# A change to a kernel

A Trainium2 kernel in raw Bass. Each change is traced through the code before it is run; then its result is given, and at the end why.

## The inputs

From the reference program:

~~~python
kernel_name = 'mk_decoder_postln_d4_seqx_r8_cb5e9e'
~~~

The reference program's inputs, by name, type and shape:

~~~text
x: float32 [32, 128, 128]
ctx_768: float32 [32, 77, 96]
mask_BxS_bf1: bool [32, 128]
mask_BxS2_bf1: bool [32, 77]
L0_attn_W_Q: float32 [32, 128, 32]
L0_attn_W_K: float32 [32, 128, 32]
L0_attn_W_V: float32 [256, 128, 1]
L0_attn_W_O: float32 [256, 1, 128]
L0_attn_b_Q: float32 [32, 32]
L0_attn_b_K: float32 [32, 32]
L0_attn_b_V: float32 [256, 1]
L0_attn_virtual_k: float32 [16, 32, 32]
L0_attn_virtual_v: float32 [16, 256, 1]
L0_xattn_Wq: float32 [128, 512]
L0_xattn_Wk: float32 [96, 512]
L0_xattn_Wv: float32 [96, 512]
L0_xattn_Wo: float32 [512, 128]
L0_xattn_bo: float32 [128]
L0_ffn_norm_scale: float32 [128]
L0_ffn_gate_w: float32 [128, 8]
L0_ffn_gate_b: float32 [8]
L0_ffn_mlp1_w: float32 [8, 128, 512]
L0_ffn_mlp1_b: float32 [8, 512]
L0_ffn_mlp2_w: float32 [8, 256, 128]
L0_ffn_mlp2_b: float32 [8, 128]
L1_attn_Wq: float32 [128, 128]
L1_attn_bq: float32 [128]
L1_attn_Wk: float32 [128, 128]
L1_attn_bk: float32 [128]
L1_attn_Wv: float32 [128, 128]
L1_attn_bv: float32 [128]
L1_attn_Wo: float32 [128, 128]
L1_attn_bo: float32 [128]
L1_xattn_w_q: float32 [128, 128]
L1_xattn_b_q: float32 [128]
L1_xattn_w_k: float32 [96, 128]
L1_xattn_b_k: float32 [128]
L1_xattn_w_v: float32 [96, 128]
L1_xattn_b_v: float32 [128]
L1_xattn_w_o: float32 [128, 128]
L1_xattn_b_o: float32 [128]
L1_ffn_router_w: float32 [128, 8]
L1_ffn_w1: float32 [8, 128, 128]
L1_ffn_w2: float32 [8, 128, 128]
L1_ffn_shared_gate_up: float32 [128, 256]
L1_ffn_shared_down: float32 [128, 128]
L1_ffn_shared_gate_w: float32 [128, 1]
L2_attn_Wq: float32 [128, 1024]
L2_attn_Wk: float32 [128, 1024]
L2_attn_Wv: float32 [128, 1024]
L2_attn_Wg: float32 [128, 1024]
L2_attn_bg: float32 [1024]
L2_attn_Wo: float32 [1024, 128]
L2_attn_ln1_w: float32 [128]
L2_attn_ln1_b: float32 [128]
L2_attn_ln2_w: float32 [128]
L2_attn_ln2_b: float32 [128]
L2_attn_W1: float32 [128, 512]
L2_attn_b1: float32 [512]
L2_attn_W2: float32 [512, 128]
L2_attn_b2: float32 [128]
L2_xattn_Wq: float32 [128, 128]
L2_xattn_Wk: float32 [96, 128]
L2_xattn_Wv: float32 [96, 128]
L2_xattn_W_film_in: float32 [128, 256]
L2_xattn_b_film_in: float32 [256]
L2_xattn_W_film_out: float32 [128, 256]
L2_xattn_b_film_out: float32 [256]
L2_xattn_g_norm_in: float32 [128]
L2_xattn_b_norm_in: float32 [128]
L2_xattn_g_norm_out: float32 [128]
L2_xattn_b_norm_out: float32 [128]
L2_xattn_g_ffn: float32 [128]
L2_xattn_b_ffn: float32 [128]
L2_xattn_W1: float32 [128, 512]
L2_xattn_b1: float32 [512]
L2_xattn_W2: float32 [512, 128]
L2_xattn_b2: float32 [128]
L2_xattn_log_dt: float32 [128]
L2_xattn_A_re: float32 [128, 64]
L2_xattn_A_im: float32 [128, 64]
L2_xattn_C_re: float32 [128, 64]
L2_xattn_C_im: float32 [128, 64]
L2_xattn_D_skip: float32 [128]
L2_xattn_mod_gate: float32 []
L2_ffn_Wg: float32 [128, 8]
L2_ffn_W1: float32 [8, 128, 512]
L2_ffn_b1: float32 [8, 512]
L2_ffn_W2: float32 [8, 512, 128]
L2_ffn_b2: float32 [8, 128]
L3_attn_Wq: float32 [128, 128]
L3_attn_bq: float32 [128]
L3_attn_Wk: float32 [128, 128]
L3_attn_bk: float32 [128]
L3_attn_Wv: float32 [128, 128]
L3_attn_bv: float32 [128]
L3_xattn_Wq: float32 [128, 128]
L3_xattn_bq: float32 [128]
L3_xattn_Wk: float32 [128, 96]
L3_xattn_bk: float32 [128]
L3_xattn_Wv: float32 [128, 96]
L3_xattn_bv: float32 [128]
L3_xattn_Wo: float32 [128, 128]
L3_xattn_bo: float32 [128]
L3_ffn_scale: float32 [128]
L3_ffn_centroids: float32 [8, 128]
L3_ffn_up_w: float32 [8, 128, 512]
L3_ffn_down_w: float32 [8, 256, 128]
~~~

## The kernel

This version passes the check below. Parts that the changes do not touch are left out, as marked.

~~~python
import math
from collections import namedtuple
from contextlib import ExitStack, contextmanager
import concourse.bass as bass
from concourse import mybir
ACT = mybir.ActivationFunctionType
ALU = mybir.AluOpType
AXX = mybir.AxisListType.X
F32 = mybir.dt.float32
U8 = mybir.dt.uint8
BF16 = mybir.dt.bfloat16
B_ALL = 32
P = 128
NB = 8
# ... lines 15 to 22 left out
def sublayer(nc, names):
    with ExitStack() as ctx:
# ... lines 25 to 33 left out
        for v in nums[1:] + [None]:
            if v is None or v != prev + 1:
                nc.gpsimd.sem_clear(range(first, prev + 1))
# ... lines 37 to 54 left out
def dve_ln_apply(nc, dve, E, s, k, src, dst, scale=None, shift=None):
# ... lines 56 to 70 left out
def dve_layernorm(nc, dve, E, s, k, src, dst, scale=None, shift=None):
# ... lines 72 to 75 left out
def act_layernorm(nc, act, E, s, k):
    act.wait_ge(s.ln_var, k + 1)
    nc.scalar.activation(E.ln_std[k % 8][:], E.ln_mv[k % 8][:, :, 1], ACT.Sqrt,
                         bias=E.eps5[:]).then_inc(s.ln_std, 1)
def act_rstd(nc, act, E, s, k):
    act.wait_ge(s.ln_var, k + 1)
    nc.scalar.activation(E.ln_std[k % 8][:], E.ln_mv[k % 8][:, :, 1], ACT.Ln, bias=E.eps5[:]).then_inc(s.ln_std, 1)
# ... lines 83 to 104 left out
    E.x_all = t("x_res", [P, B_ALL, P]); E.ctx_all = t("ctx_T", [DC, B_ALL, L])
    E.vmask_all = t("vmask8", [P, B_ALL, L], U8); E.tmask_all = t("tmask8", [P, B_ALL], U8)
    E.act_warm = t("act_warm", [P, 1])
    E.ln_stats = [t(f"ln_stats{i}", [P, GB, 6]) for i in range(8)]
    E.ln_mv = [t(f"ln_mv{i}", [P, GB, 2]) for i in range(8)]
    E.ln_std = [t(f"ln_std{i}", [P, GB]) for i in range(8)]
    E.ln_rstd = [t(f"ln_rstd{i}", [P, GB]) for i in range(8)]
    E.ps = ctx.enter_context(nc.psum_tensor("banks", [P, 8, 512], F32))
    def scratch(c):
        return lambda n, s: c.enter_context(nc.sbuf_tensor(f"{n}_{nc.next_id()}", s, F32))
    E.scratch = scratch
def l0_attn(nc, E):
    W, PS = E.w, E.ps
    NB = B_ALL
    H, D, DV, VK = 32, 32, 8, 16
    K = P + VK
    BV = H * 32
    SHIFT = [p if p % 16 >= 8 else p + 8 for p in range(32)]
    NJ = H * D // P
# ... lines 124 to 132 left out
    FIRST = ["X", "K0", "Q0", "V", "K1", "Q1", "K2", "Q2", "K3", "Q3"]
    def due(n):
        return [(item, n // NPR + 1) for item in TAKE[n % NPR]] if n // NPR + 1 < NP else []
    with sublayer(nc, "cst vkc one xt_ps xt kq_ps raw flip0 flip1 cosm sinm rot v_ps v s_ps mx sub_a sub ex pt_ps pt z_ps shuf lnz rz zt o_ps res" + LN) as (s, ctx):
# ... lines 137 to 175 left out
        with nc.Block() as block:
# ... lines 177 to 279 left out
            def _(act):
                nc.scalar.preload_act_table_set(EXP_LN)
                def take(item, p):
# ... lines 283 to 298 left out
                    bias = W.bq if a else W.bk
                    for jj in range(2):
                        ins = nc.scalar.activation(RAW[:, q % 2, a, jj, :], bank[:, jj * PTOK:(jj + 1) * PTOK], ACT.Identity,
                                                   bias=bias[:, 2 * r + jj:2 * r + jj + 1])
# ... lines 303 to 355 left out
            def _(dve):
# ... lines 357 to 394 left out
                def spread(m):
                    dve.wait_ge(s.z_ps, 2 * m + 2)
                    nc.vector.stream_shuffle(RZ[:, m % 2], z_of(m), SHIFT).then_inc(s.shuf, 1)
# ... lines 398 to 425 left out
def l0_xattn(nc, E, prefetch=()):
    W, PS = E.w, E.ps
    H, D = 8, 64
    NJ = H * D // P
# ... lines 430 to 433 left out
    with sublayer(nc, "xt_ps xt u_ps ua ud vz pz rb s_ps mx sub ex sm rz nm pt_ps pt zt_ps zt o_ps res w_ld" + LN) as (s, ctx):
# ... lines 435 to 449 left out
        def done(eng, u):
            if u % 2 == 0:
                eng.wait_ge(s.ua, u // 2 + 1)
            else:
                eng.wait_ge(s.ud, u // 2 + 1)
# ... lines 455 to 605 left out
def moe(nc, E, kind, prefetch=(), store=None):
    W, PS = E.w, E.ps
    NB = B_ALL
# ... lines 609 to 615 left out
    NPAIR = NG // 2
# ... lines 617 to 628 left out
        gp, k = divmod(u, S)
# ... lines 630 to 642 left out
    with sublayer(nc, "rm_stats rm_var rm_m2 rm_ms rm_std rm_rstd tn two xt_ps xt cn cn_ps cn_row lg_ps lg lgz m8 m8m rep sel sub ex "
# ... lines 644 to 679 left out
        with nc.Block() as block:
            @block.tensor
            def _(pe):
# ... lines 683 to 738 left out
                def down(u):
# ... lines 740 to 752 left out
                    if kind == "silu":
                        w2 = [W.sd[:] if e == NE else W.w2[:, e, :]]
                    else:
                        w2 = [W.w2[:, e, j, :] for j in range(hb)]
# ... lines 757 to 769 left out
                def bias(gp):
                    for g in (2 * gp, 2 * gp + 1):
                        pe.wait_ge(s.wtT, g + 1)
                        side_free(pe, f"B{g}")
                        for b in range(GB):
                            ins = nc.tensor.matmul(side(f"B{g}")[:, b * P:(b + 1) * P], WTT[:, g % 2, b * P:(b + 1) * P], W.b2, start=True, stop=True)
                        ins.then_inc(s.b2_ps, 1)
# ... lines 777 to 807 left out
            def _(act):
                def root(gp):
                    act.wait_ge(s.rm_ms, gp + 1)
                    nc.scalar.activation(std[:, gp % 2], ms[:, gp % 2], ACT.Ln, bias=eps[:]).then_inc(s.rm_std, 1)
# ... lines 812 to 834 left out
                def final_root(gp):
                    act.wait_ge(s.f_var, gp + 1)
                    nc.scalar.activation(FLV[:], FMV[:, :, 1], ACT.Ln, bias=E.eps5[:]).then_inc(s.f_ln, 1)
# ... lines 838 to 869 left out
                for u, (e, g) in enumerate(units):
                    if u >= 2 and kind in ("gelu", "silu"):
                        act.wait_ge(s.y_ps, u - 1)
                    if kind == "gelu":
                        for j in range(4):
                            act.wait_ge(s.h_ps, first[u] + j + 1)
                            ins = nc.scalar.activation(HT[:, u % 2, j, :], PS[:, (first[u] + j) % 4, :], ACT.Gelu,
                                                       bias=W.b1[:, e, j:j + 1]).then_inc(s.act_done, 1)
# ... lines 878 to 970 left out
            def _(dve):
# ... lines 972 to 1038 left out
                def share(gp):
# ... lines 1040 to 1048 left out
                    nc.vector.tensor_reduce(DEN[:], SX[:] if kind == "swiglu" else EX[:], AXX, ALU.add).then_inc(s.den, 1)
# ... lines 1050 to 1121 left out
                if kind == "swiglu":
                    nc.vector.tensor_copy(b1p[:], W.b1[:, :, 0, :])
                    nc.vector.tensor_scalar(b1lin[:], W.b1[:, :, 1, :], 1.0, None, ALU.add).then_inc(s.b1, 1)
                    dve.wait_ge(s.b1, 1)
# ... lines 1126 to 1172 left out
                dve.wait_ge(s.f_rs, NPAIR)
# ... lines 1174 to 1179 left out
SORTED = 8 * ROWS + 8 * P
ROW = 132
RESULTS = 2 * ROWS + (2 * B_ALL + 8) * P
def routed(nc, E, kind, rows, results, prefetch=(), store=None):
    W, PS = E.w, E.ps
    NB = B_ALL
# ... lines 1186 to 1188 left out
    NPAIR = NB // PB
    rms = kind in ("swiglu", "gated")
    K = 1 if kind == "gated" else 2
    NT = K * NB + NE - 1
    hb = {"swiglu": 2, "gelu": 4, "gated": 2}[kind]
    UP = 4 * P
    B1 = 4 if K == 2 else 0
    FIRST = UP + B1
    STAGED = FIRST + hb * P
    eps = {"swiglu": E.eps5, "gated": E.eps6}.get(kind)
    DOWN_SCALE = 1.0 / SLOPE if kind == "swiglu" else 1.0
    R = E.x
    LD, WB, ST, HELD = 8, 4, 4, 8
    FAR = float(1 << 20)
    copies = {"gated": {"act": (0, STAGED)}, "gelu": {"pool": (0, FIRST), "dve": (FIRST, STAGED)},
              "swiglu": {"act": (0, FIRST), "pool": (FIRST, STAGED)}}[kind]
    with sublayer(nc, "rm_stats rm_var rm_m2 rm_ms rm_std rm_rstd src xt_ps xt cn cn_ps cn_row lg_ps lg m8 m8m rep sel sub ex selx den rden wt "
# ... lines 1206 to 1221 left out
        BASE = sb("BASE", [P, NPAIR + 1, NE]); POS = sb("POS", [P, PB, NE]); IND = sb("IND", [P, PB, NE])
# ... lines 1223 to 1225 left out
        GE = sb("GE", [P, NT, NE]); GS = sb("GS", [P, NT, NE]); EJ = sb("EJ", [P, NT]); RW = sb("RW", [P, NT])
        LIM = sb("LIM", [P, NT]); AWAY = sb("AWAY", [P, NT]); DUMP = sb("DUMP", [P, NT])
        EJI = typed("EJI", [P, NT], mybir.dt.int32); RWI = typed("RWI", [P, NT], mybir.dt.int32)
        XR = sb("XR", [P, LD, ROW]); WR = sb("WR", [P, WB, STAGED]); XC = sb("XC", [P, 2, P]); HT = sb("HT", [P, 2, hb, P])
        T1 = sb("T1", [P, 2, 2, P]); T2 = sb("T2", [P, 2, 2, P]); T3 = sb("T3", [P, 2, 2, P])
        Y = sb("Y", [P, ST, P]); DST = typed("DST", [P, ST], mybir.dt.uint32)
        FST = sb("FST", [P, 2, GB, 6]); FMV = sb("FMV", [P, 2, GB, 2]); FLV = sb("FLV", [P, 2, GB]); FRS = sb("FRS", [P, 2, GB]); FNM = sb("FNM", [P, 2, GB])
        loads = (s.ld0, s.ld1, s.ld2, s.ld3, s.ld4, s.ld5, s.ld6, s.ld7)
        fetched = (s.g0, s.g1, s.g2, s.g3, s.g4, s.g5, s.g6, s.g7)
        stored = E.stored
        def rows_of(g):
            return slice(g * GB, (g + 1) * GB)
        def turn_bank(g):
            return PS[:, g % 2, :]
        def logit_bank(gp):
            return PS[:, 2 + gp % 2, 0:PB * NE]
# ... lines 1242 to 1249 left out
        def held(eng, table, j, top):
            n = min(HELD, NT - j)
            regs = [eng.alloc_register(f"held{nc.next_id()}") for _ in range(n)]
            eng.load(regs, table[0:1, j:j + n])
            return [eng.snap(r, donate=True, min_val=0, max_val=top) for r in regs]
        def expert(e, part):
            return W.wall.rearrange("p e n -> p (e n)")[:, bass.ds(e * STAGED + part[0], part[1] - part[0])]
        def staged(eng, j):
            for who, sem in (("act", s.copy_act), ("pool", s.copy_pool), ("dve", s.copy_dve)):
                if who in copies:
                    eng.wait_ge(sem, j + 1)
        with nc.Block() as block:
            @block.tensor
            def _(pe):
# ... lines 1264 to 1289 left out
                def spread(gp):
                    pe.wait_ge(s.wt, gp + 1)
                    for g in (2 * gp, 2 * gp + 1):
                        if g >= 1:
                            pe.wait_ge(s.wtt, g)
                        for b in range(GB):
                            ins = nc.tensor.transpose(PS[0:NE, 6, b * P:(b + 1) * P], WT[:, gp % 2, (g % 2) * GB + b, :], E.ident)
                        ins.then_inc(s.wt_ps, 1)
                def bias(gp):
                    for g in (2 * gp, 2 * gp + 1):
                        pe.wait_ge(s.wtt, g + 1)
                        if g >= 1:
                            pe.wait_ge(s.base, g)
                        for b in range(GB):
                            ins = nc.tensor.matmul(PS[:, 7, b * P:(b + 1) * P], WTT[:, g % 2, b * P:(b + 1) * P], W.b2, start=True, stop=True)
                        ins.then_inc(s.b2_ps, 1)
# ... lines 1306 to 1334 left out
                pe.wait_ge(s.const, 2)
                for gp in range(NPAIR):
                    if gp + 1 < NPAIR:
                        turn(gp + 1)
# ... lines 1339 to 1347 stand in the diff
                for j in range(NT + 2):
                    if j < NT:
                        turn_rows(j)
                    if 1 <= j <= NT:
# ... lines 1352 to 1354 left out
            @block.sync
            def _(sp):
                for dst, part in prefetch:
                    sp.dma_start(dst, part).then_inc(s.w_ld, 16)
                sp.wait_ge(s.tab, 1)
                at = held(nc.sync, RWI, 0, SORTED - P)
                sp.wait_ge(E.moved, 16 * K * NB)
                for j in range(NT):
                    if j >= LD:
                        sp.wait_ge(s.t_ps, j - LD + 1)
                        sp.wait_ge(s.dst, j - LD + 1)
                        if K == 2:
                            sp.wait_ge(s.y_sb, j - LD + 1)
                    sp.dma_start(XR[:, j % LD, :], rows[bass.ds(at[j % HELD], P), :]).then_inc(loads[j % LD], 16)
                    if (j + 1) % HELD == 0 and j + 1 < NT:
                        at = held(nc.sync, RWI, j + 1, SORTED - P)
                for o in range(ST):
                    sp.wait_ge(stored[o], 16 * len(range(o, NT, ST)))
                took = results[0:K * ROWS].rearrange("(k p t) d -> p k (t d)", k=K, p=P)
                for g in range(NG):
                    sp.dma_start(G[:, g], took[:, :, g * GT:(g + 1) * GT]).then_inc(fetched[g], 16)
                if prefetch:
                    sp.wait_ge(s.w_ld, 16 * len(prefetch))
                if store is not None:
# ... lines 1379 to 1383 left out
            def _(act):
                def root(gp):
                    act.wait_ge(s.rm_ms, gp + 1)
                    nc.scalar.activation(std[:, gp % 2], ms[:, gp % 2], ACT.Ln, bias=eps[:]).then_inc(s.rm_std, 1)
# ... lines 1388 to 1416 left out
                def columns_of_weights(gp):
                    for g in (2 * gp, 2 * gp + 1):
                        act.wait_ge(s.wt_ps, g + 1)
                        if g >= 2:
                            act.wait_ge(s.b2_ps, g - 1)
                        nc.scalar.copy(WTT[:, g % 2, :], PS[0:NE, 6, :]).then_inc(s.wtt, 1)
# ... lines 1423 to 1432 left out
                def bend(j):
# ... lines 1434 to 1438 left out
                    elif kind == "gelu":
                        if j >= 2:
                            act.wait_ge(s.y_ps, j - 1)
                        for c in range(4):
                            act.wait_ge(s.h_ps, 2 * j + 1 + c // 2)
                            ins = nc.scalar.activation(HT[:, j % 2, c, :], up_bank(j, c // 2)[:, (c % 2) * P:(c % 2 + 1) * P], ACT.Gelu,
                                                       bias=WR[:, j % WB, UP + c:UP + c + 1])
# ... lines 1446 to 1448 left out
                        if j >= 2:
                            act.wait_ge(s.hid, j - 1)
                        nc.scalar.activation(T2[:, j % 2], T1[:, j % 2], ACT.Silu, scale=SLOPE).then_inc(s.h_act, 1)
                def rows_out(j):
                    act.wait_ge(s.y_ps, j + 1)
                    if j >= ST:
                        act.wait_ge(stored[j % ST], 16 * (j // ST))
                    nc.scalar.activation(Y[:, j % ST, :], down_bank(j), ACT.Identity, scale=XR[:, j % LD, P + 1:P + 2]).then_inc(s.y_sb, 1)
                def final_root(g):
                    act.wait_ge(s.f_var, g + 1)
                    nc.scalar.activation(FLV[:, g % 2], FMV[:, g % 2, :, 1], ACT.Ln, bias=E.eps5[:]).then_inc(s.f_ln, 1)
                    act.wait_ge(s.f_ln, g + 1)
                    nc.scalar.activation(FRS[:, g % 2], FLV[:, g % 2], ACT.Exp, scale=-0.5).then_inc(s.f_rs, 1)
                def final_apply(g):
                    act.wait_ge(s.f_nm, g + 1)
                    for b in range(GB):
                        x = E.x[:, g * GB + b, :]
                        ins = nc.scalar.activation(x, x, ACT.Identity, bias=FNM[:, g % 2, b:b + 1], scale=FRS[:, g % 2, b:b + 1])
# ... lines 1467 to 1472 left out
                for gp in range(NPAIR):
                    if gp + 1 < NPAIR:
                        if rms:
                            root(gp + 1)
                        source(gp + 1)
                    if K == 2:
# ... lines 1479 to 1486 stand in the diff
                for j in range(NT + 2):
                    if "act" in copies and j < NT:
                        if j % HELD == 0:
                            es = held(nc.scalar, EJI, j, NE - 1)
                        stage(j, es[j % HELD])
                    if rms and j < NT:
                        columns(j)
                    if 1 <= j <= NT:
                        bend(j - 1)
                    if kind == "swiglu" and j >= 2:
# ... lines 1497 to 1504 left out
            def _(pool):
                def move(gp):
# ... lines 1507 to 1512 left out
                    for i in range(PB):
                        t = gp * PB + i
                        for k in range(K):
                            nc.gpsimd.indirect_dma_start(out=rows, out_offset=bass.IndirectOffsetOnAxis(ap=IDX[:, k, t:t + 1], axis=0),
                                                         in_=SRC[:, t, k, :], in_offset=None,
                                                         bounds_check=SORTED - 1, oob_is_err=False).then_inc(E.moved, 16)
# ... lines 1519 to 1523 left out
                def send(j):
                    pool.wait_ge(s.dst, j + 1)
                    pool.wait_ge(s.y_sb, j + 1)
                    nc.gpsimd.indirect_dma_start(out=results, out_offset=bass.IndirectOffsetOnAxis(ap=DST[:, j % ST:j % ST + 1], axis=0),
                                                 in_=Y[:, j % ST, :], in_offset=None,
                                                 bounds_check=RESULTS - 1, oob_is_err=False).then_inc(stored[j % ST], 16)
# ... lines 1530 to 1547 left out
            def _(dve):
# ... lines 1549 to 1591 left out
                def share(gp):
# ... lines 1593 to 1596 left out
                    nc.vector.tensor_reduce(DEN[:], SX[:] if kind == "swiglu" else EX[:], AXX, ALU.add).then_inc(s.den, 1)
# ... lines 1598 to 1646 left out
                def table():
                    dve.wait_ge(s.total, NPAIR)
                    nc.vector.tensor_tensor(CNT[:], BASE[:, NPAIR, :], E.ebase, ALU.subtract).then_inc(s.cnt, 1)
# ... lines 1650 to 1659 left out
                    nc.vector.tensor_tensor(GE[:], bc(E.tileno[:, 0:NT].unsqueeze(2), [P, NT, NE]), bc(UPTO[:].unsqueeze(1), [P, NT, NE]),
# ... lines 1661 to 1663 left out
                    nc.vector.tensor_tensor(GS[:], GE[:], bc(STEP[:].unsqueeze(1), [P, NT, NE]), ALU.mult).then_inc(s.gs, 1)
# ... lines 1665 to 1670 left out
                    nc.vector.scalar_tensor_tensor(RW[:], E.tileno[:, 0:NT], float(P), RW[:], ALU.mult, ALU.add).then_inc(s.row, 1)
# ... lines 1672 to 1675 left out
                def padding():
# ... lines 1677 to 1685 left out
                    nc.vector.tensor_tensor(GS[:], GE[:], bc(DIFF[:].unsqueeze(1), [P, NT, NE]), ALU.mult).then_inc(s.gd, 1)
# ... lines 1687 to 1689 left out
                    nc.vector.scalar_tensor_tensor(LIM[:], E.tileno[:, 0:NT], -float(P), LIM[:], ALU.mult, ALU.add).then_inc(s.lim1, 1)
                    dve.wait_ge(s.lim1, 1)
                    nc.vector.tensor_scalar(LIM[:], LIM[:], VEND[:, 0:1], E.part[:, 0:1], ALU.add, ALU.is_le).then_inc(s.lim, 1)
                    dve.wait_ge(s.lim, 1)
                    nc.vector.tensor_scalar(AWAY[:], LIM[:], FAR, None, ALU.mult).then_inc(s.far, 1)
                def destination(j):
                    dve.wait_ge(loads[j % LD], 16 * (j // LD + 1))
                    if j >= ST:
                        dve.wait_ge(stored[j % ST], 16 * (j // ST))
                    nc.vector.tensor_scalar(DST[:, j % ST:j % ST + 1], XR[:, j % LD, P:P + 1], AWAY[:, j:j + 1], DUMP[:, j:j + 1],
                                            ALU.add, ALU.min).then_inc(s.dst, 1)
                def columns(j):
                    dve.wait_ge(s.t_ps, j + 1)
                    if j >= 2:
                        dve.wait_ge(s.h_ps, 2 * (j - 1))
# ... lines 1705 to 1710 left out
                def clip(j):
                    b1 = WR[:, j % WB, UP:FIRST]
# ... lines 1713 to 1716 left out
                    for c in range(2):
                        ins = nc.vector.tensor_scalar(T1[:, j % 2, c, :], up_bank(j, 0)[:, c * P:(c + 1) * P], b1[:, c:c + 1], 7.0, ALU.add, ALU.min)
                    ins.then_inc(s.h_clip, 1)
                    dve.wait_ge(s.h_ps, 2 * j + 2)
                    for c in range(2):
                        ins = nc.vector.tensor_scalar(T3[:, j % 2, c, :], up_bank(j, 1)[:, c * P:(c + 1) * P], b1[:, 2 + c:3 + c], 8.0, ALU.add, ALU.min)
# ... lines 1723 to 1731 left out
                    else:
                        dve.wait_ge(s.h_clip, 2 * j + 2)
                        nc.vector.scalar_tensor_tensor(HT[:, j % 2], T3[:, j % 2], -6.0, T2[:, j % 2], ALU.max, ALU.mult).then_inc(s.hid, 1)
                def rows_out(j):
                    dve.wait_ge(s.y_ps, j + 1)
                    if j >= ST:
                        dve.wait_ge(stored[j % ST], 16 * (j // ST))
                    if K == 2:
                        nc.vector.tensor_scalar(Y[:, j % ST, :], down_bank(j), XR[:, j % LD, P + 1:P + 2], None, ALU.mult).then_inc(s.y_sb, 1)
                    else:
                        nc.vector.tensor_copy(Y[:, j % ST, :], down_bank(j)).then_inc(s.y_sb, 1)
                def combine(g):
                    if K == 1:
                        dve.wait_ge(fetched[g], 16)
# ... lines 1746 to 1778 left out
                nc.vector.tensor_scalar(DUMP[:], E.tileno[:, 0:NT], float(P), E.part[:, 0:1], ALU.mult, ALU.add).then_inc(s.const, 1)
# ... lines 1780 to 1784 left out
                if kind == "swiglu":
                    lin = W.wall[:, :, UP + 2:UP + 4]
# ... lines 1787 to 1793 left out
                for gp in range(NPAIR):
                    pick(gp)
                    slots(gp)
                    if rms and gp + 2 < NPAIR:
# ... lines 1798 to 1801 left out
                if K == 2:
                    base(NPAIR - 1)
                padding()
                dve.wait_ge(s.far, 1)
                for j in range(NT + 3):
                    if j < NT:
# ... lines 1808 to 1813 left out
                    if 1 <= j <= NT:
                        if kind == "swiglu":
# ... lines 1816 to 1819 left out
                    if j >= 2 and j - 2 < NT and kind != "swiglu":
                        rows_out(j - 2)
                for g in range(NG + 1):
                    if g < NG:
                        combine(g)
                        final_stats(g)
                    if g >= 1:
# ... lines 1827 to 1833 stand in the diff
def l1_attn(nc, E):
    W, PS = E.w, E.ps
    H, D = 16, 8
    NG = B_ALL // GB
    KW = P + 1
    NW = P + H
    with sublayer(nc, "xt_ps xt q_ps k_ps v_ps mq rq kb mk eq ek qf kf v one kv_ps ks kvd n_ps den rz zn zt_ps zt o_ps rb res nb" + LN) as (s, ctx):
# ... lines 1841 to 1848 left out
        with nc.Block() as block:
# ... lines 1850 to 1915 left out
            def _(act):
                nc.scalar.preload_act_table_set(EXP_LN)
                act.wait_ge(s.nb, 1)
                for i in range(-1, NG + 2):
# ... lines 1920 to 1931 left out
                    if g < NG:
# ... lines 1933 to 1935 left out
                        nc.scalar.activation(EQ[:, g % 2, :], bank_q, ACT.Relu, scale=-1.0, bias=NB_Q[:]).then_inc(s.mq, 1)
                        if g >= 2:
                            act.wait_ge(s.n_ps, g - 1)
                        nc.scalar.activation(QF[:, g % 2, :], bank_q, ACT.Relu, bias=W.bq).then_inc(s.rq, 1)
# ... lines 1940 to 2023 left out
def xattn16(nc, E, prefetch=()):
    W, PS = E.w, E.ps
    NB = B_ALL
# ... lines 2027 to 2032 left out
    with sublayer(nc, "xt_ps xt k_ps k kd v_ps v one q_ps q s_ps mx sub ex sm rz nm pt_ps pt z_ps zt o_ps rb res w_ld" + LN) as (s, ctx):
# ... lines 2034 to 2061 left out
        with nc.Block() as block:
# ... lines 2063 to 2137 left out
            def _(act):
                nc.scalar.preload_act_table_set(EXP_LN)
                def unit(g, u):
# ... lines 2141 to 2146 left out
                    elif u == 1:
# ... lines 2148 to 2150 left out
                        nc.scalar.activation(KT[:, g % 2].rearrange("p b l -> p (b l)"), bank[:, 0:CG], ACT.Identity, bias=W.bk).then_inc(s.k, 1)
                    elif u == 3:
# ... lines 2153 to 2155 left out
                        nc.scalar.activation(QT[:, g % 2, :], bank, ACT.Identity, bias=W.bq).then_inc(s.q, 1)
# ... lines 2157 to 2255 left out
def gla(nc, E):
    W, PS = E.w, E.ps
    NG = B_ALL // GB
    D, C, NJ = 64, 64, 8
# ... lines 2260 to 2273 left out
    with sublayer(nc, "pair st var lnv rs nm xn xt gb u eg lg lm sq1 sq2 c1 c2 ss1 ss2 ssm lss rn n1 n2 va exs kqd rt dece dec t1 t2 qdt at s1 "
                      "o1 ot res") as (s, ctx):
        sb = E.scratch(ctx)
        ST = sb("ST", [P, GB, 6]); MV = sb("MV", [P, GB, 2]); LV = sb("LV", [P, GB]); RS = sb("RS", [P, GB]); NM = sb("NM", [P, GB])
# ... lines 2278 to 2284 left out
        def rows(k):
# ... lines 2286 to 2293 left out
        def ready(eng, u):
            eng.wait_ge(s.pair, POS[u] + 1)
        def freed(eng, n, t):
            if n == "X":
                eng.wait_ge(s.xt, t + 1)
            elif n == "G":
                eng.wait_ge(s.gb, t + 1)
            elif n == "K1":
                eng.wait_ge(s.c1, t + 1)
            elif n == "K2":
                eng.wait_ge(s.c2, t + 1)
            elif n == "V":
                eng.wait_ge(s.va, t + 1)
            elif n == "T1":
                eng.wait_ge(s.t1, t + 1)
            elif n == "T2":
                eng.wait_ge(s.t2, t + 1)
            elif n == "ES":
                eng.wait_ge(s.exs, t + 1)
            elif n == "DF":
                eng.wait_ge(s.dece, t + 1)
            elif n == "SC":
                eng.wait_ge(s.at, t + 1)
            elif n == "QS":
                eng.wait_ge(s.qdt, t + 1)
                eng.wait_ge(s.s1, t + 1)
            elif n == "O":
                eng.wait_ge(s.ot, t + 1)
            else:
                eng.wait_ge(s.res, t + 1)
        with nc.Block() as block:
# ... lines 2325 to 2405 left out
            def _(act):
                nc.scalar.preload_act_table_set(EXP_LN)
                for n, t in ORDER:
# ... lines 2409 to 2411 left out
                    if n == "ap":
                        act.wait_ge(s.var, t + 1)
                        nc.scalar.activation(LV[:], MV[:, :, 1], ACT.Ln, bias=E.eps5[:]).then_inc(s.lnv, 1)
# ... lines 2415 to 2422 left out
                    elif n == "X":
# ... lines 2424 to 2426 left out
                        nc.scalar.activation(XT[:, p], pr[:, 0:GT], ACT.Identity, bias=W.ln1b, scale=W.ln1w).then_inc(s.xt, 1)
# ... lines 2428 to 2455 left out
                    elif n == "l":
                        act.wait_ge(s.eg, t + 1)
                        nc.scalar.activation(LA[:, p], LA[:, p], ACT.Ln, bias=E.one[:]).then_inc(s.lg, 1)
# ... lines 2459 to 2461 left out
                    elif n == "r":
# ... lines 2463 to 2465 left out
                        nc.scalar.activation(RN[:, p], SS[:, p], ACT.Exp, scale=-0.5, bias=E.ln2_20[:]).then_inc(s.rn, 1)
# ... lines 2467 to 2585 left out
def l2_tail(nc, E, A, M, u_dram, fo_dram):
# ... lines 2587 to 2604 left out
    with sublayer(nc, "st_a var_a ln_a rs_a nm_a xn st_o var_o ln_o rs_o nm_o ex_ st_i var_i ln_i rs_i nm_i xi "
# ... lines 2606 to 2608 left out
        ST = sb("ST", [P, 3, 2, GB, 6]); MV = sb("MV", [P, 3, 2, GB, 2]); LV = sb("LV", [P, 3, 2, GB])
        RS = sb("RS", [P, 3, 2, GB]); NM = sb("NM", [P, 3, 2, GB])
# ... lines 2611 to 2625 left out
        def freed(eng, n, t):
            if n == "TX":
                eng.wait_ge(s.xt, t + 1)
            elif n == "TE":
                eng.wait_ge(s.xe, t + 1)
            elif n == "K":
                eng.wait_ge(s.k, t + 1)
            elif n == "V":
                eng.wait_ge(s.v, t + 1)
            elif n == "Q":
                eng.wait_ge(s.q, t + 1)
            elif n == "H":
                eng.wait_ge(s.hid, t + 1)
            elif n == "Y":
                eng.wait_ge(s.res, t + 1)
            elif n == "A":
                eng.wait_ge(s.at, t + 1)
            elif n == "C":
                eng.wait_ge(s.ct, t + 1)
            else:
                eng.wait_ge(s.fc, t + 1)
        with nc.Block() as block:
# ... lines 2648 to 2734 left out
            def _(act):
                def root(kind, g):
                    c, _, var, lnv, rs, _ = ln[kind]
                    act.wait_ge(var, g + 1)
                    nc.scalar.activation(LV[:, c, g % 2], MV[:, c, g % 2, :, 1], ACT.Ln, bias=E.eps5[:]).then_inc(lnv, 1)
# ... lines 2740 to 2747 left out
                for i in range(-3, NG + 1):
                    if 0 <= i + 2 < NG:
# ... lines 2750 to 2753 left out
                        nc.scalar.activation(XT[:], bank("TX", g), ACT.Identity, bias=A.ln2b, scale=A.ln2w).then_inc(s.xt, 1)
                        for j in range(NH):
# ... lines 2756 to 2758 left out
                            nc.scalar.activation(HT[:, j, :], bank("H", NH * g + j), ACT.Gelu, bias=A.fb1[:, j:j + 1]).then_inc(s.hid, 1)
# ... lines 2760 to 2936 left out
def s4d_kernel(nc, E, k_dram, prefetch=()):
    W, PS = E.w, E.ps
    NA, NJ = 8, 16
    NT = NJ + 2 * NA
    HD = P // 2
    DB = 512 // NJ
    with sublayer(nc, "dt dta ph0 ph kk kr r1 r2 rc er era si q1 q2 q3 q4 q5 q6 sin1 exp1 prod pq z m1 m2 g0 g k_ps ks0 ks1 zero k_st w_ld") as (s, ctx):
# ... lines 2944 to 2952 left out
        with nc.Block() as block:
# ... lines 2954 to 2991 left out
            def _(dve):
# ... lines 2993 to 3054 left out
                def factors(h):
# ... lines 3056 to 3062 left out
                    v.tensor_tensor(G[:, h], PH[:, h, :, NJ + NA:NT], bc(QC[:, at].unsqueeze(2), part), ALU.mult).then_inc(s.m2, 1)
# ... lines 3064 to 3162 left out
def l2_close(nc, E, fo_dram, prefetch):
# ... lines 3164 to 3172 left out
    with sublayer(nc, "in0 in1 in2 fb m1 m2 st_a var_a ln_a rs_a nm_a xn tx xt h_ps hid y_ps rb xb res st_o var_o ln_o rs_o nm_o po g1 g2 "
# ... lines 3174 to 3177 left out
        ST = sb("ST", [P, 3, GB, 6]); MV = sb("MV", [P, 3, GB, 2]); LV = sb("LV", [P, 3, GB]); RS = sb("RS", [P, 3, GB]); NM = sb("NM", [P, 3, GB])
# ... lines 3179 to 3181 left out
        with nc.Block() as block:
# ... lines 3183 to 3219 left out
            def _(act):
                def root(c, g, var, lnv, rs):
                    act.wait_ge(var, g + 1)
                    nc.scalar.activation(LV[:, c], MV[:, c, :, 1], ACT.Ln, bias=E.eps5[:]).then_inc(lnv, 1)
                    act.wait_ge(lnv, g + 1)
                    nc.scalar.activation(RS[:, c], LV[:, c], ACT.Exp, scale=-0.5).then_inc(rs, 1)
                for i in range(NG + 3):
# ... lines 3227 to 3237 left out
                    if i < NG:
# ... lines 3239 to 3247 left out
                        nc.scalar.activation(XT[:], bank("TX", g), ACT.Identity, bias=W.ln2b, scale=W.ln2w).then_inc(s.xt, 1)
                        for j in range(NH):
# ... lines 3250 to 3252 left out
                            nc.scalar.activation(HT[:, j, :], bank("H", NH * g + j), ACT.Gelu, bias=W.fb1[:, j:j + 1]).then_inc(s.hid, 1)
# ... lines 3254 to 3339 left out
def l3_attn(nc, E):
# ... lines 3341 to 3343 left out
    with sublayer(nc, "xt_ps xt q_ps q k_ps k v_ps v one s_ps mx sub ex pt_ps pt z_ps rz res" + LN) as (s, ctx):
# ... lines 3345 to 3349 left out
        with nc.Block() as block:
# ... lines 3351 to 3404 left out
            def _(act):
                nc.scalar.preload_act_table_set(EXP_LN)
                for i in range(-1, NG + 2):
# ... lines 3408 to 3419 left out
                    if g < NG:
# ... lines 3421 to 3423 left out
                        nc.scalar.activation(QT[:, g % 2, :], bank_q, ACT.Identity, bias=W.bq).then_inc(s.q, 1)
                        act.wait_ge(s.k_ps, g + 1)
                        nc.scalar.activation(KT[:, g % 2, :], bank_k, ACT.Identity, bias=W.bk).then_inc(s.k, 1)
# ... lines 3427 to 3492 left out
def decoder(nc, dram, out):
    with ExitStack() as top:
        E = Environment()
        E.weights = {}
        alloc_common(nc, top, E)
        E.moved = top.enter_context(nc.semaphore("moved"))
        E.stored = [top.enter_context(nc.semaphore(f"stored{o}")) for o in range(4)]
        scratch_dram = lambda n, shape: nc.dram_tensor(n, shape, F32, kind="Internal").ap()
        k_dram = scratch_dram("s4d_k_dram", [P, 2 * P])
        u_dram = scratch_dram("s4d_u_dram", [P, B_ALL, P])
        fo_dram = scratch_dram("film_dram", [P, B_ALL, 2 * P])
        sorted_rows = scratch_dram("sorted_rows", [SORTED, ROW])
        expert_results = scratch_dram("expert_results", [RESULTS, P])
# ... lines 3506 to 3511 left out
        def place(layers, at, end=REGION, own=None, own_keys=()):
# ... lines 3513 to 3542 left out
        E.ident, E.ones_row, E.eps5, E.eps6, E.one = c["ident"], c["ones_row"], c["eps5"], c["eps6"], c["one"]
        E.ln2_20, E.headmask, E.flip, E.mask4 = c["ln2_20"], c["headmask"], c["flip"], c["mask4"]
        E.before, E.ebase, E.tileno, E.part, E.rowno = c["before"], c["ebase"], c["tileno"], c["part"], c["rowno"]
        c, later = consts(top, "a_")
        E.blockmask = c["blockmask"]
        E.gla_sum, E.gla_after, E.gla_upto, E.gla_tril = c["gla_sum"], c["gla_after"], c["gla_upto"], c["gla_tril"]
        def run(layer, fn, **kw):
            E.w = E.weights[layer]
            fn(nc, E, **kw)
# ... lines 3552 to 3557 left out
        later += place(["l0_xattn", "l0_ffn", "l1_attn"], 0)
        with ExitStack() as first:
# ... lines 3560 to 3564 left out
            with ExitStack() as pre:
# ... lines 3566 to 3575 left out
                run("s4d", s4d_kernel, k_dram=k_dram, prefetch=ready + later)
            whole()
            run("l0_attn", l0_attn)
        l1_cross = place(["l1_xattn"], 10253)
        def chunks(name, *stages):
            with ExitStack() as bufs:
                E.r = bufs.enter_context(nc.sbuf_tensor("r_" + name, [P, NB, P], F32))
                E.xt = bufs.enter_context(nc.sbuf_tensor("xt_" + name, [P, NB * P], F32))
                for i in range(PASSES):
                    at = chunk(i)
                    for layer, fn, kw in stages:
                        run(layer, fn, **kw(i))
            whole()
        block_of = lambda a, n: a[n * ZROWS:(n + 1) * ZROWS].rearrange("(p q) d -> p (q d)", q=8)
# ... lines 3590 to 3596 stand in the diff
        E.r_all = region[:, RESID:RESID + B_ALL * P].rearrange("p (b d) -> p b d", b=B_ALL)
        run("l2_attn", gla)
        l2_tail(nc, E, E.weights["l2_attn"], E.weights["l2_mix"], u_dram, fo_dram)
        E.y_all = region[:, REGION - B_ALL * P:REGION].rearrange("p (b d) -> p b d", b=B_ALL)
        close, experts = place(["l2_ffw"], 0), place(["l2_ffn"], FFW, REGION - B_ALL * P)
        s4d_conv(nc, E, k_dram, u_dram, close)
        run("l2_ffw", l2_close, fo_dram=fo_dram, prefetch=experts)
        run("l2_ffn", l2_ffn, prefetch=place(["l3_attn", "l3_xattn"], REGION - B_ALL * P))
        run("l3_attn", l3_attn)
        run("l3_xattn", l3_xattn, prefetch=place(["l3_ffn"], 0, 10542))
        run("l3_ffn", l3_ffn, store=out, rows=sorted_rows, results=expert_results)
def layout(i):
    import numpy as np
    col = lambda v: v.reshape(-1, 1)
    row = lambda v: v.reshape(1, -1)
    rep = lambda v: np.broadcast_to(v.reshape(1, -1), (P, v.size))
    split = lambda w: w.reshape(w.shape[0] // P, P, w.shape[1]).transpose(1, 0, 2)
    esplit = lambda w: w.reshape(w.shape[0], w.shape[1] // P, P, w.shape[2]).transpose(2, 0, 1, 3)
# ... lines 3615 to 3620 left out
    for n in "QK":
        l0["w" + n.lower()] = g("W_" + n).transpose(1, 0, 2).reshape(P, 1024)
        l0["b" + n.lower()] = g("b_" + n).reshape(8, P).T
    heads = np.array([8 * r + 4 * a + h for r in range(4) for h in range(4) for a in range(2)])
    perm = (heads[:, None] * 8 + np.arange(8)[None]).reshape(-1)
    vk = g("virtual_k").reshape(16, 8, 4, 32).transpose(2, 3, 1, 0)
    v = g("virtual_v")[:, :, 0].reshape(16, 32, 8)[:, heads].reshape(16, 4, 8, 8)
    vv = np.zeros((8, 16, 4, 8, 2, 8), np.float32)
# ... lines 3629 to 3631 left out
    wo = np.zeros((4, 8, 2, 8, P), np.float32)
    wo[:, :, 0] = g("W_O")[:, 0, :][perm].reshape(4, 8, 8, P)
    put("l0_attn", **l0, wv=g("W_V")[:, :, 0].T[:, perm], bv=rep(g("b_V").reshape(-1)[perm]), wo=wo.reshape(4, P, P).transpose(1, 0, 2),
        vk=vk.reshape(P, 8, 16), vv=vv.reshape(P, 4, P))
    g = lambda n: i["L0_xattn_" + n]
# ... lines 3637 to 3644 stand in the diff
    put("l1_xattn", wq=g("w_q"), wk=g("w_k"), wv=g("w_v"), wo=g("w_o"), bq=col(g("b_q")), bk=col(g("b_k")), bv=rep(g("b_v")), bo=rep(g("b_o")))
    g = lambda n: i["L1_ffn_" + n]
    put("l1_ffn", gw=np.concatenate([g("router_w"), g("shared_gate_w")], 1), w1=g("w1").transpose(1, 0, 2), w2=g("w2").transpose(1, 0, 2),
        sgu=g("shared_gate_up"), sd=g("shared_down"))
    g = lambda n: i["L2_attn_" + n]
    halves = lambda w: w.reshape(-1, 8, 2, 64).transpose(0, 2, 1, 3).reshape(-1, 1024)
    put("l2_attn", wq=halves(g("Wq")), wk=halves(g("Wk")), wv=halves(g("Wv")), wg=halves(g("Wg")), bg=rep(halves(g("bg"))), wo=split(g("Wo")),
        ln1w=col(g("ln1_w")), ln1b=col(g("ln1_b")),
        ln2w=col(g("ln2_w")), ln2b=col(g("ln2_b")), fw1=g("W1"), fb1=g("b1").reshape(4, P).T, fw2=split(g("W2")), fb2=rep(g("b2")))
    g = lambda n: i["L2_xattn_" + n]
    put("l2_mix", wq=g("Wq"), wk=g("Wk"), wv=g("Wv"), wf=np.concatenate([g("W_film_in"), g("W_film_out")], 1),
        bf=rep(np.concatenate([g("b_film_in"), g("b_film_out")])), gin=rep(g("g_norm_in")), bin=rep(g("b_norm_in")),
        mg=np.broadcast_to(g("mod_gate").reshape(1, 1), (P, 1)))
    twice = lambda w: np.tile(w.T, (2, 1))
    put("s4d", log_dt=rep(g("log_dt")), a_re=twice(g("A_re")), a_im=twice(g("A_im")), c_re=twice(g("C_re")), c_im=twice(g("C_im")), dskip=row(g("D_skip")))
    put("l2_ffw", ln2w=col(g("g_ffn")), ln2b=col(g("b_ffn")), gout=rep(g("g_norm_out")), bout=rep(g("b_norm_out")),
        fw1=g("W1"), fb1=g("b1").reshape(4, P).T, fw2=split(g("W2")), fb2=rep(g("b2")))
    g = lambda n: i["L2_ffn_" + n]
    put("l2_ffn", gw=g("Wg"), w1=g("W1").transpose(1, 0, 2), b1=g("b1").reshape(8, 4, P).transpose(2, 0, 1), w2=esplit(g("W2")), b2=g("b2"))
# ... lines 3664 to 3668 left out
    put("l3_ffn", scale=col(g("scale")), gw=g("centroids").T,
        wall=np.concatenate([g("up_w").transpose(1, 0, 2), esplit(g("down_w")).reshape(P, 8, 2 * P)], 2))
    d["x"] = i["x"].transpose(1, 0, 2)
    d["ctxT"] = i["ctx_768"].transpose(2, 0, 1)
    d["vmask"] = np.broadcast_to(i["mask_BxS2_bf1"].view(np.uint8)[None], (P, B_ALL, L))
    d["tmask"] = i["mask_BxS_bf1"].view(np.uint8).T
    d["zeros"] = np.zeros((ZROWS, ROW), np.float32)
    return {k: np.ascontiguousarray(a) for k, a in d.items()} | shape_constants()
def shape_constants():
    import numpy as np
    f = np.float32
    p, q = np.arange(P)[:, None], np.arange(P)[None]
    full = lambda v: np.full((P, 1), v, f)
    c = {"c_ident": np.eye(P, dtype=f), "c_ones_row": np.ones((1, P), f), "c_eps5": full(1e-5), "c_eps6": full(1e-6),
         "c_one": full(1), "c_ln2_20": full(20 * np.log(2)),
         "c_headmask": (p // 8 == np.arange(16)[None]).astype(f), "a_blockmask": (p // 8 == q // 8).astype(f),
         "k_times": np.broadcast_to(np.concatenate([np.arange(16), np.arange(0, P, 16), np.arange(0, P, 16)]).astype(f), (P, 32)).copy(),
# ... lines 3686 to 3720 left out
~~~

## The check

Each version is built for the chip and then run in the instruction-level simulator with its race detector on. The run must end, and the outputs must be finite and agree with the reference within bounds. A version can fail by a data race, a semaphore race, a deadlock, NaN or inf, wrong values, a read of memory that it has not written, or a refusal by the build. The simulator fills memory that was never written with NaN and refuses most reads of bytes that still belong to an earlier tile. The race detector takes semaphore waits and drains, with what follows from them, as order. Queue order serves between TensorE's matmuls and transposes, except in the row-tile case below; on another engine it does not order a compute instruction's write after an earlier compute instruction's read, whatever the distance. It also counts as data races, when nothing orders them, two engines on one PSUM bank and 32-partition quadrant, reads included; two matmuls from different row tiles of one tiling mode into one bank and quadrant; and two Pool instructions in which different Q7 cores both read or both write the same 16 partitions, the cores being counted from each operand's start partition. A wait on an engine's compute instruction covers its earlier compute instructions. Most reads of SBUF or PSUM bytes last written under another tensor's name are refused, padding included.

## Change 1, to the kernel above

~~~diff
--- before.py
+++ after.py
@@ -1339,9 +1339,12 @@
                     ranks(gp)
                     if gp + 1 < NPAIR:
                         logits(gp + 1)
-                    if K == 2:
-                        spread(gp)
-                        bias(gp)
+                    if K == 2 and gp:
+                        spread(gp - 1)
+                        bias(gp - 1)
+                if K == 2:
+                    spread(NPAIR - 1)
+                    bias(NPAIR - 1)
                 pe.wait_ge(s.total, NPAIR)
                 if K == 2:
                     pe.wait_ge(s.base, NG)
@@ -1479,8 +1482,10 @@
                         soften(gp)
                     if gp + 1 < NPAIR:
                         take(gp + 1)
-                    if K == 2:
-                        columns_of_weights(gp)
+                    if K == 2 and gp:
+                        columns_of_weights(gp - 1)
+                if K == 2:
+                    columns_of_weights(NPAIR - 1)
                 act_table(nc, E, ACT.Gelu if kind == "gelu" else ACT.Silu)
                 if "act" in copies:
                     act.wait_ge(s.tab, 1)
@@ -1827,7 +1832,7 @@
                         final_shift(g - 1)
         for h in (E.moved, *E.stored):
             nc.gpsimd.sem_clear(range(h.num, h.num + 1))
-def l0_ffn(nc, E, **kw): moe(nc, E, "swiglu", **kw)
+def l0_ffn(nc, E, **kw): routed(nc, E, "swiglu", **kw)
 def l1_ffn(nc, E, **kw): moe(nc, E, "silu", **kw)
 def l2_ffn(nc, E, **kw): moe(nc, E, "gelu", **kw)
 def l3_ffn(nc, E, **kw): routed(nc, E, "gated", **kw)
@@ -3590,7 +3595,7 @@
         clean = [(block_of(sorted_rows, n), block_of(dram["zeros"], 0)) for n in range(SORTED // ZROWS)]
         nothing = lambda i: {}
         chunks("a", ("l0_xattn", l0_xattn, lambda i: {"prefetch": (list(l1_cross) if i == 0 else []) + clean[i::PASSES]}))
-        run("l0_ffn", l0_ffn)
+        run("l0_ffn", l0_ffn, rows=sorted_rows, results=expert_results)
         run("l1_attn", l1_attn)
         run("l1_xattn", l1_xattn, prefetch=place(["l2_attn"], 0, RESID) + place(["l1_ffn"], RESID, 10253) + place(["l2_mix"], 11908))
         run("l1_ffn", l1_ffn)
@@ -3637,8 +3642,9 @@
     put("l0_xattn", wq=g("Wq"), wk=g("Wk"), wv=g("Wv"), wo=split(g("Wo")), bo=rep(g("bo")))
     g = lambda n: i["L0_ffn_" + n]
     put("l0_ffn", scale=col(g("norm_scale")), gw=g("gate_w"), gb=rep(g("gate_b")),
-        w1=g("mlp1_w").reshape(8, P, 256, 2).transpose(1, 0, 3, 2), b1=g("mlp1_b").reshape(8, 2, P, 2).transpose(2, 0, 3, 1),
-        w2=esplit(g("mlp2_w")), b2=g("mlp2_b"))
+        b2=g("mlp2_b"),
+        wall=np.concatenate([g("mlp1_w").reshape(8, P, 256, 2).transpose(1, 0, 3, 2).reshape(P, 8, 512),
+                             g("mlp1_b").reshape(8, 2, P, 2).transpose(2, 0, 3, 1).reshape(P, 8, 4), esplit(g("mlp2_w")).reshape(P, 8, 2 * P)], 2))
     g = lambda n: i["L1_attn_" + n]
     put("l1_attn", wq=g("Wq").T, wk=g("Wk").T, wv=g("Wv").T, wo=g("Wo").T, bq=col(g("bq")), bk=rep(g("bk")), bv=rep(g("bv")), bo=rep(g("bo")))
     g = lambda n: i["L1_xattn_" + n]
~~~

### Trace

1. Hunks in order.
 - PE loop: `spread`/`bias` (banks 6 and 7, `wtt`, `wt_ps`, `b2_ps`, `base`) move from `gp` to `gp - 1`, with a tail for `NPAIR - 1`.
 - ACT loop: `columns_of_weights` moves the same way.
 - `l0_ffn` becomes `routed(..., "swiglu")`.
 - The call gains `rows=sorted_rows, results=expert_results`.
 - Host layout: `w1`, `b1`, `w2` are joined into `wall`; `scale`, `gw`, `gb`, `b2` stay.

2. Constants of the new mode: K = 2, NT = 2*32 + 8 - 1 = 71, hb = 2, UP = 512, B1 = 4, FIRST = 516, STAGED = 516 + 256 = 772. Before this change only "gated" (K = 1) used `routed`, so every K == 2 branch is newly live.

3. Is `wall` laid out as read?
 - Per expert: `mlp1_w` (8, P, 256, 2) becomes [P, 8, 2, 256], i.e. 256 gate columns, then 256 linear columns, 512 in all.
 - The bias (8, 2, P, 2) under transpose(2,0,3,1) becomes [P, 8, kind, half]: gate0, gate1, lin0, lin1.
 - `clip` uses `b1[:, c:c + 1]` for gate and `b1[:, 2 + c:3 + c]` for linear. The one added through `lin = W.wall[:, :, UP + 2:UP + 4]` hits the linear pair, which fits the limits 8.0 and -6.0.
 - `esplit` gives [P, 8, 2, 128], 256 columns.
 - The sum is 512 + 4 + 256 = 772 = STAGED. Hidden unit half*128 + p agrees between up and down weights. The scale 1/SLOPE cancels Silu(SLOPE*x) as SLOPE*x*sigmoid.

4. Does packing move? Old floats per partition: 4096 + 32 + 2048 = 6176. New: 8*772 = 6176. The placed total is unchanged.

5. Can the shifted loop deadlock?
 - PE at gp: turn(gp+1), ranks(gp), logits(gp+1), spread(gp-1), bias(gp-1). ACT at gp: root/source(gp+1), soften(gp), take(gp+1), columns_of_weights(gp-1). DVE at gp: pick(gp), slots(gp), left-out lines, and after the loop `base(NPAIR - 1)`. That tail implies `base(gp - 1)` inside the loop, but the line itself is left out.
 - gp = 0: PE runs neither helper; ACT runs none.
 - gp = 1: spread(0), g = 0: waits `wt` >= 1, set by share(0). Writes bank 6, `wt_ps` = 1. g = 1: waits `wtt` >= 1. ACT reaches columns_of_weights(0) after take(2), which needs the turn(2) that PE issued earlier in the same trip. It sets `wtt` = 1, PE gives `wt_ps` = 2, ACT gives `wtt` = 2.
 - bias(0): g = 0 waits `wtt` >= 1 and fills bank 7, `b2_ps` = 1. g = 1 waits `wtt` >= 2 and `base` >= 1. The latter is base(0) on DVE in trip 1 after slots(1), whose ranks(1) PE already issued. No ring.

6. Would the unshifted form have closed a ring? bias(0) in trip 0 would wait `base` >= 1, reached only after slots(1), which needs ranks(1) of trip 1. The shift is what removes that ring, and it agrees with the DVE tail.

7. Middle trip gp = 4: spread(3) handles g = 6, 7. g = 6 waits `wtt` >= 6, from columns_of_weights(2). ACT for g = 6 waits `b2_ps` >= 5, i.e. bias for g = 4 done, so `WTT[:, 0]` is free. g = 7 waits `b2_ps` >= 6, satisfied in bias(2). Bank 7 for g = 6 waits `base` >= 6 and for g = 7 `base` >= 7, served by DVE trip 4 if base(3) stands there. Slots and counts agree.

8. Is `WT[:, gp % 2]` overwritten early? share(gp+1) reuses the slot of gp-1, read by spread(gp-1) in PE trip gp. Any `wt_ps` >= 2*gp guard in DVE is left out (1593 to 1646). If present it can be met: spread(gp-1) needs only `wt` >= gp and `wtt`, and ACT trip gp needs soften(gp), take(gp+1), none requiring share(gp+1). So a guard cannot deadlock. Its existence is not shown.

9. Last trip and tail: PE runs spread/bias(NPAIR-2), then (NPAIR-1). ACT mirrors it before `act_table`. base(NPAIR-1) on DVE follows its loop. PE then waits `base` >= NG, so bank 7 has been drained, and bank 6 too, because `b2_ps` follows `wtt`. Later up and down banks are therefore ordered. ACT's later `act.wait_ge(s.tab, 1)` needs DVE table(), which waits `total` >= NPAIR from slots, not anything after ACT's wait.

10. Does base write E.x (`R = E.x`) while ACT source reads it? base(gp-1) waits on `b2_ps`, presumably. That follows `wtt` from columns_of_weights(gp-1), which stands after source(gp-1) on ACT. A wait on ACT's instruction covers its earlier ones. The order holds through that chain. The groups of source(gp+1) are disjoint.

11. Tile loop. At j = 8 the load into XR slot 0 waits `t_ps` >= 1, `dst` >= 1, `y_sb` >= 1; with swiglu ACT `rows_out` reads the scale in XR, covered by `y_sb`. Y at j = 4 waits `stored[0]` >= 16, so slot 0 is free. DST likewise. Each in-flight store slot has its own semaphore. At j = 70: 70 % 4 = 2, with the wait `16 * 17`, and tiles 2, 6, ..., 66 are 17 tiles. Right. The register refill at j = 63 loads entries 64 to 70, n = 7.

12. DRAM bounds: with left-out ROWS taken as 32*128 = 4096, RESULTS = 8192 + 72*128, and 71 dump tiles fit. SORTED has eight expert regions plus slack.

13. Are the sorted rows written before being read? `clean` copies of zeros run in the l0_xattn chunks, already before l0_ffn. Next, l3_ffn now finds L0 leftovers in padding rows. They are finite; `AWAY` adds FAR and `ALU.min` picks DUMP, so they land in dump rows. L3 is not harmed. SP waits `stored` and the block end precedes L3's writes.

14. Reused semaphores: `E.moved` and `E.stored` now serve two layers. L0 ends with the `sem_clear` loop after the Block and inside `sublayer`. SP waited `16 * K * NB` = 1024 on `moved` and full counts on `stored`, so no increment is outstanding. L3 starts at zero. The barriers in `sublayer` and at block exit are left out.

15. Operands: Pool copies of `wall` go SBUF to SBUF; ACT and DVE read PSUM; ACT scale is a [P, 1] slice. All legal. Space: SRC at K = 2 is about 33 KiB, WR 4*772*4 = 12,352 B. The region size and other tensors are left out, so no total can be formed. The r_/xt_ buffers of chunks are freed before this layer. The width of `E.tileno` (71 needed) is also unseen.

16. Weighing: no fault found in the printed lines. The riskiest access is the bank 7 rewrite in the shifted `bias`, closed by `pe.wait_ge(s.base, g)` with the DVE tail `base(NPAIR - 1)`. Remaining doubts are SBUF space, a WT guard in left-out lines, and newly live K == 2 code. The forecast is a pass.

Verdict before the run: it passes the check (chance of passing: 75 in 100).

### Result

The version failed with a semaphore race.

~~~text
SemaphoreRace: Pool (I-50247) drains, which waits for semaphore $100 moved to reach 1536, the software DGE's count for the DMAs it queued on it, but the semaphore is at 512 after being decremented or cleared without a dma_reset: on hardware Pool is still waiting (dma_reset the semaphore before clearing it).
~~~

## Trying a fix

A Pool drain expects `moved` at 1536, but it holds 512. In L0, K = 2 and NB = 32, so `move` queues 64 indirect DMAs on `E.moved`: 1024. The closing `nc.gpsimd.sem_clear(range(h.num, h.num + 1))` zeroes the semaphore but not the software DGE's count. L3 has K = 1 and adds 32 DMAs: the semaphore reaches 512, the count 1024 + 512 = 1536. The line `def l0_ffn(nc, E, **kw): routed(nc, E, "swiglu", **kw)` sets this off by making a second user. `E.stored` has the same slip: 71 tiles leave 288, 288, 288 and 272, and L3's 39 add 160, 160, 160 and 144. A repair must give each layer counts that start together. Resetting the DGE count would also do; separate semaphores need only printed calls and keep every wait's threshold.

~~~diff
--- before.py
+++ after.py
@@ -3503,4 +3503,6 @@
         E.moved = top.enter_context(nc.semaphore("moved"))
         E.stored = [top.enter_context(nc.semaphore(f"stored{o}")) for o in range(4)]
+        l3_moved = top.enter_context(nc.semaphore("l3_moved"))
+        l3_stored = [top.enter_context(nc.semaphore(f"l3_stored{o}")) for o in range(4)]
         scratch_dram = lambda n, shape: nc.dram_tensor(n, shape, F32, kind="Internal").ap()
         k_dram = scratch_dram("s4d_k_dram", [P, 2 * P])
@@ -3610,4 +3612,5 @@
         run("l3_attn", l3_attn)
         run("l3_xattn", l3_xattn, prefetch=place(["l3_ffn"], 0, 10542))
+        E.moved, E.stored = l3_moved, l3_stored
         run("l3_ffn", l3_ffn, store=out, rows=sorted_rows, results=expert_results)
 def layout(i):
~~~

L3 now queues its software DMAs on five semaphores that L0 never used, so `l3_moved` and its DGE count both reach 512, and the `l3_stored` pairs agree as well. Each layer still clears its own set. The new cost is five more semaphores held throughout, beside left-out name lists. A later fault in L3 or wrong L0 values could still have been hidden, but the run had already got as far as L3's DMAs. Chance of passing: 84 in 100.

The patched version passed the check.

The run confirms that separate semaphores for L3 remove the fault and that five more fit; it was not made on a chip. The patch cures the fault without adding order, and keeps the whole change. It gives up five semaphores held throughout `decoder`. The clears still have no dma_reset, so a third `routed` call on either set would bring the fault back. That separate sets were needed for `E.stored` was not tested alone.

## Why change 1 failed

A Pool drain that comes after more DMAs are queued on a semaphore compares the semaphore with the software DGE's own count of the DMAs queued on it, and a clear without a dma_reset leaves that count standing. The rule comes from the message. In the passing kernel the same clear stood, but `l3_ffn` was the only printed `routed` call and the last layer, so no DMA was queued on the semaphore after it. By the message, Pool would still be waiting on a chip, so a hang; not run there.

The trace in hindsight. Step 14 went wrong. It visited the deciding line, `nc.gpsimd.sem_clear(range(h.num, h.num + 1))`, and concluded "L3 starts at zero". It checked that no increment was outstanding and assumed that the semaphore value is the only state. The rule about the second count comes with the message; the printed code showed every fact that it applies to: `E.moved` allocated once, `.then_inc(E.moved, 16)` on a Pool DMA, a clear with no dma_reset beside it, and the diff turning one `routed` call into two.

Step 7 names a trip that does not exist. Bank 6 is copied whole, so GB is 4; eight `fetched` semaphores serve eight groups, two to a pair, so NPAIR is 4 and `gp` ends at 3. `spread(3)` and `bias(3)` run in the tail, and `base(3)` is the DVE tail call. This did not decide the result.

Step 16 then named the bank 7 rewrite as the riskiest access and passed over the reuse of the semaphores by two layers, which was new as well. The recounts in steps 2, 3, 4 and 11 hold. The shifted `spread` and `bias` were not what the message reports, and the patched version passed with them in place.

To carry over. When a change makes later code reuse a semaphore that Pool-issued DMAs increment, look for a decrement or a `sem_clear` between the uses that has no dma_reset. Compare the total queued since the last dma_reset with the value that the semaphore can reach at a later Pool drain.
